# A change to a kernel

A Trainium2 kernel in raw Bass for eight cores. Each change is traced through the code before it is run; then its result is given, and at the end why.

## The inputs

From the reference program:

~~~python
kernel_name = 'mk_seq_postln_d1_jaxref_1024_7f197d'
~~~

The reference program's inputs, by name, type and shape, before any split over the cores:

~~~text
L0_attn_x: float32 [8, 2048, 1024]
L0_attn_W_qkv: float32 [3072, 1024]
L0_attn_b_qkv: float32 [3072]
L0_attn_W_gate: float32 [1024, 1024]
L0_attn_b_gate: float32 [1024]
L0_ffn_wqkv: float32 [2, 1024, 1536]
L0_ffn_q_scale: float32 [2, 64]
L0_ffn_k_scale: float32 [2, 64]
L0_ffn_wo: float32 [2, 512, 1024]
L0_ffn_ln_g: float32 [2, 1024]
L0_ffn_ln_b: float32 [2, 1024]
L0_ffn_w1: float32 [2, 1024, 5460]
L0_ffn_b1: float32 [2, 5460]
L0_ffn_w2: float32 [2, 2730, 1024]
L0_ffn_b2: float32 [2, 1024]
~~~

## The kernel

This version passes the check below. Parts that the changes do not touch are left out, as marked.

~~~python
import numpy as np
import ml_dtypes
from contextlib import ExitStack
import concourse.bass as bass
import concourse.mybir as mybir
from concourse.alu_op_type import AluOpType as OP
from concourse.bass_utils import run_bass_kernel_spmd
F32 = mybir.dt.float32
BF16 = mybir.dt.bfloat16
FP16 = mybir.dt.float16
AX = mybir.AxisListType
AF = mybir.ActivationFunctionType
BB = ml_dtypes.bfloat16
T, D, DJ = 2048, 1024, 8
NB, BT = 4, 512
XW = 16 + BT
HEADS, DH, INNER = 8, 64, 512
WIN = 512
HID = 2730
NPC = 22
TAIL = HID - 21 * 128
QK_SCALE = 8.0
NSTEP = 8
NSLOT = 5
NLOAD = 19
C_K, C_V, C_G, C_Q = 0, 8, 16, 24
C_L, C_LW = 32, 70
O_B1A, O_B1G, O_B2, O_LG, O_LB, O_KS, O_QS = 0, 22, 44, 52, 60, 68, 69
N_VEC = C_L + 2 * C_LW
SEM_NAMES = (
# ... lines 31 to 40 left out
) + tuple(f"wa_in{m}" for m in range(8))
def weave(main, side, lo=0.0, hi=1.0):
    out, n, k = [], len(main), 0
    for i, p in enumerate(main):
        out.append(p)
        f = ((i + 1) / n - lo) / (hi - lo)
        upto = len(side) if i == n - 1 else max(0, min(len(side), int(round(f * len(side)))))
        out += side[k:upto]
        k = max(k, upto)
    return out
def a0_pieces(b, m0=0, m1=DJ):
    return [("a0", b, m, x) for m in range(m0, m1) for x in "GKVQ"]
def ln_stats(kind, i):
    out = [("lq", kind, i, 0)]
    for j in range(DJ):
        if j + 1 < DJ:
            out.append(("lq", kind, i, j + 1))
        out.append(("lst", kind, i, j))
    return out + [("lch", kind, i)]
def qkv_pieces(n):
    out = []
    for c in range(DJ + 2):
        if c >= 2:
            out.append(("zn", n, c - 2))
        if c < DJ:
            out.append(("qk", n, c))
        if 1 <= c <= DJ:
            out.append(("ss", n, c - 1))
        if c % 2 == 1 and c < DJ:
            out.append(("v", n, c // 2))
        if c >= 2:
            out += [("zs", n, c - 2), ("ro", n, c - 2)]
    return out
def attn_pieces(n, fill=()):
    out, k = [], 0
    for u in range(16 + 2):
        if 1 <= u <= 16:
            out.append(("nm", n, u - 1))
        if u < 16:
            out.append(("sc", n, u))
        upto = len(fill) * (2 * u + 1) // 33
        out += fill[k:upto]
        k = max(k, upto)
        if u >= 2:
            out.append(("av", n, u - 2))
            if (u - 2) % 4 == 3:
                out.append(("ot", n, (u - 2) // 4))
        if 1 <= u <= 16:
            out.append(("tp", n, u - 1, 0))
        upto = len(fill) * (2 * u + 2) // 33
        out += fill[k:upto]
        k = max(k, upto)
        if 1 <= u <= 16:
            out.append(("tp", n, u - 1, 1))
    return out
def w1_pieces(n):
    return [("w1", n, c, x) for c in range(NPC - 1) for x in "ga"] + [("w1", n, NPC - 1, "t")]
def w2_pieces(n):
    return [("w2", n, dc, h) for dc in range(DJ) for h in range(4)]
def build_order():
    o = []
    lap = [[("lap", b, jp) for jp in range(4)] for b in range(NB)]
    wo = [[("wo", n, m) for m in range(DJ)] for n in range(NSTEP)]
    hn = [[("hn", n, h) for h in range(2)] for n in range(NSTEP)]
    for b, m in ((0, 0), (1, 0), (0, 1), (1, 1), (0, 2), (0, 3), (1, 2), (0, 4), (0, 5), (1, 3),
                 (0, 6), (0, 7)):
        o += a0_pieces(b, m, m + 1)
    o += weave(a0_pieces(1, 4, 5), ln_stats("A", 0))
    o += weave(a0_pieces(1, 5, 7), lap[0], 0.0, 0.7)
    o += weave(qkv_pieces(0), a0_pieces(1, 7) + a0_pieces(2, 0, 1)) + ln_stats("A", 1)
    o += attn_pieces(0, weave(a0_pieces(2, 1), lap[1], 0.1, 0.6))
    o += ln_stats("A", 2) + wo[0]
    q = qkv_pieces(1)
    o += weave(q, weave(a0_pieces(3, 0, 2), lap[2], 0.0, 0.4)) + ln_stats("F", 0)
    o += attn_pieces(1, weave(a0_pieces(3, 2), hn[0], 0.5, 0.9))
    for n in range(NSTEP):
        l, b = n // NB, n % NB
        side = [("hal", n)]
        if n + 1 < NSTEP:
            side += wo[n + 1]
        if l == 1 and b > 0:
            side += fin_pieces(b - 1)
        if n == 0:
            o += weave(w1_pieces(n), side + ln_stats("A", 3) + lap[3], 0.0, 0.9)
        else:
            o += weave(w1_pieces(n), side, 0.0, 0.5)
        w2 = w2_pieces(n)
        if n + 1 < NSTEP:
            o += w2[:2] + ln_stats("F", n + 1)
            w2 = w2[2:]
        if n + 2 < NSTEP:
            q = qkv_pieces(n + 2)
            q = q[:3] + [hn[n + 1][0]] + q[3:12] + [hn[n + 1][1]] + q[12:]
            o += weave(q, w2[:8])
            o += attn_pieces(n + 2, w2[8:])
        else:
            o += weave(w2, hn[n + 1] if n + 1 < NSTEP else [])
    o += fin_pieces(NB - 1)
    return o
def fin_pieces(b):
    return [("yadd", b, h) for h in range(2)] + ln_stats("Y", b) + [("yap", b, j) for j in range(DJ)]
class Prog:
    def __init__(self, nc):
        self.nc = nc
        self.st = ExitStack()
        self.order = build_order()
        self._number()
        self._declare_dram()
        self._alloc()
        self.S = {n: self.st.enter_context(nc.semaphore(n)) for n in SEM_NAMES}
    def _number(self):
        self.F, self.RB, self.SQ = {}, {}, {}
        self.LQ, self.LAP, self.HC, self.NAP = {}, {}, {}, {}
        self.AI = {}
        filled = sq = lq = ap = halo = 0
        attn = False
        banks = [0, 1, 2]
        for p in self.order:
            k = p[0]
            attn = attn or k == "sc"
            if k == "a0":
                self.AI.setdefault(p[1:3], len(self.AI))
            if k in ("a0", "v", "wo", "w1", "tp") or (k == "w2" and p[3] == 0):
                if k == "tp":
                    r = 2
                elif k == "w1" or (k == "wo" and p[1]) or not attn:
                    r = banks[0]
                else:
                    r = next(x for x in banks if x != 2)
                banks.remove(r)
                banks.append(r)
                self.RB[p[:3] if k == "w2" else p] = r
            if k in ("a0", "lst", "qk", "ss", "zs", "v", "sc", "tp", "av", "wo", "w1") \
                    or (k == "w2" and p[3] == 3):
                filled += 1
                self.F[p] = filled
            if k in ("lq", "qk"):
                self.SQ[p] = sq % 4
                sq += 1
            if k == "lch":
                self.LQ[p[1:]] = lq
                self.LAP[p[1:]] = ap
                lq += 1
            if k in ("lap", "hn", "yap"):
                ap += 1
                self.NAP[p] = ap
            if k == "lap" and p[2] == 3 and p[1] < NB - 1:
                halo += 1
                self.HC["x1", p[1] + 1] = halo
            if k == "hal":
                n, b = p[1], p[1] % NB
                if b < NB - 1:
                    halo += 1
                    self.HC["x2", n + 1] = halo
                if 1 <= n < NB:
                    halo += 1
                    self.HC["x3", n] = halo
        for p in self.order:
            if p[0] in ("lq", "lst"):
                self.LQ[p[1:3]] = self.LQ[p[1], p[2]]
    def _declare_dram(self):
        nc = self.nc
        def inp(name, shape, dt=F32):
            return nc.dram_tensor(name, shape, dt, kind="ExternalInput").ap()
# ... lines 205 to 217 left out
        self.dout = nc.dram_tensor("outT", [D, T], F32, kind="ExternalOutput").ap()
        self.dx1 = nc.dram_tensor("x1h", [NB, 128, DJ * BT], BF16, kind="Internal").ap()
    def sb(self, name, cols, dtype=BF16):
        return self.st.enter_context(self.nc.sbuf_tensor(name, [128, cols], dtype))
    def _alloc(self):
# ... lines 223 to 225 left out
        self.WO = self.sb("WO", 4096)
        self.KT = self.sb("KT", 4 * 2 * BT, FP16)
        self.V = self.sb("V", 8 * BT)
        self.QT = self.sb("QT", 4 * BT, FP16)
        self.OT = self.QT[:].bitcast(BF16)
        self.TAB = self.sb("TAB", 4 * BT, FP16)
        self.SQB = self.sb("SQB", 4 * BT)
        self.RN = self.sb("RN", 2 * BT, F32)
        self.ZN = self.sb("ZN", BT, FP16)
        self.RA = self.sb("RA", BT, FP16)
        self.RBT = self.sb("RBT", BT, FP16)
        self.P = self.sb("P", 2 * 1280)
        self.PT = self.sb("PT", 2 * 1280)
        self.MASK = self.sb("MASK", 256)
        self.NM = self.sb("NM", 4, F32)
        self.DEN = self.sb("DEN", 4, F32)
        self.RC = self.sb("RC", 2, F32)
        self.V1 = self.sb("V1", BT, F32)
        self.R = self.sb("R", BT, F32)
        self.MR = self.sb("MR", BT, F32)
        self.RH = self.sb("RH", BT)
        self.MRH = self.sb("MRH", BT)
        self.TMP = self.sb("TMP", 2 * BT, F32)
        self.SB = self.sb("SB", DJ * BT)
        self.OB = self.SB[:].bitcast(F32)
        self.HN = self.sb("HN", DJ * BT)
        self.GT = self.sb("GT", 2 * BT)
        self.KV = self.sb("KV", BT, F32)[:]
        self.CS = self.sb("CS", BT, F32)[:]
        self.E = self.sb("E", BT, F32)[:]
        self.T1, self.T2 = self.sb("T1", BT)[:], self.sb("T2", BT)[:]
        self.KB, self.GS = self.GT[:, 0:512], self.GT[:, 512:1024]
        self.VEC = self.sb("VEC", N_VEC, F32)
        self.GB = self.sb("GB", 8, F32)
        self.QS = self.sb("QS", 2, F32)
        self.CAR = self.sb("CAR", 8, F32)
        self.CST = self.sb("CST", 4, F32)
        self.ONEM = self.sb("ONEM", 128)
        self.BD = self.sb("BD", 128)
        self.EYE = self.sb("EYE", 128)
        self.SW = self.sb("SW", 128, FP16)
        ps = self.st.enter_context(self.nc.psum_tensor("pR", [128, 3 * 512], F32))
        self.pS = self.st.enter_context(self.nc.psum_tensor("pS", [128, 2048], F32))
        self.pO = self.st.enter_context(self.nc.psum_tensor("pO", [128, 512], F32))
        self.ring = [ps[:, 512 * k:512 * (k + 1)] for k in range(3)]
        self.pT = ps[:, 1024:1536].bitcast(BF16)
        self.XTv = self.XT[:].rearrange("p (j b n) -> p j b n", j=DJ, b=NB)
    def x(self, j, b, shift=0):
        o = (j * NB + b) * XW + 16 - shift
        return self.XT[:, o:o + BT]
    def xs(self, j, b):
        return self.x(j, b, 1 if j >= 4 else 0)
    def xj(self, j0, j1, b, shift=0):
        return self.XTv[:, j0:j1, b, 16 - shift:XW - shift]
    def slot(self, i):
        return self.WA[:, 4096 * (i % NSLOT):4096 * (i % NSLOT + 1)]
    def hg(self, c):
        o = 4096 * NSLOT + 512 * c
        return self.WA[:, o:o + 512]
    def sbank(self, k):
        return self.pS[:, 512 * k:512 * (k + 1)]
    def vec(self, l, o):
        c = C_L + C_LW * l + o
        return self.VEC[:, c:c + 1]
    def kt(self, g, slot, lo, hi):
        o = (g * 2 + slot) * BT
        return self.KT[:, o + lo:o + hi]
    def asum(self, b):
        return self.HN if b == 1 else self.SB
    def lsrc(self, kind, i, j):
        if kind == "A":
            return self.asum(i)[:, BT * j:BT * (j + 1)]
        if kind == "F":
            return self.xs(j, i % NB)
        return self.x(j, i)
    @staticmethod
    def window(n, t):
        return (4 - t if n % NB else 0), t + 1
    def pe(self, e):
        S, F = self.S, self.F
# ... lines 306 to 308 left out
        for p in self.order:
# ... lines 310 to 350 left out
            elif k == "qk":
                _, n, c = p
                l, b = n // NB, n % NB
                if c == 0:
                    if l == 0:
                        e.wait_ge(S["l_ap"], self.NAP["lap", b, 3])
                        e.wait_ge(S["wqkv_in"], 48)
                        e.wait_ge(S["prep"], 6)
                        if b:
                            e.wait_ge(S["halo"], self.HC["x1", b])
                    else:
                        e.wait_ge(S["x3"], 8 * (b + 1))
                        e.wait_ge(S["wqkv_in"], 96)
                        if b:
                            e.wait_ge(S["halo"], self.HC["x3", b])
                    if n_sc:
                        e.wait_ge(S["p_exp"], 2 * n_sc)
# ... lines 368 to 445 left out
            elif k == "tp":
                _, n, u, hd = p
                U = 16 * n + u
# ... lines 449 to 456 left out
            elif k == "av":
                _, n, u = p
                g, t = u // 4, u % 4
                U = 16 * n + u
# ... lines 461 to 481 left out
            elif k == "wo":
# ... lines 483 to 489 left out
                ins.then_inc(S["filled"], 1)
                free[r] = ("x2", 8 * n + m + 1)
            elif k == "w1":
                _, n, c, x = p
                i = NLOAD * n + c // 2
# ... lines 495 to 498 left out
                for j in range(DJ):
                    if c == 0 and x == "g":
                        e.wait_ge(S["hn"], 8 * n + j + 1)
                    ins = e.matmul(bank[0:wd, :],
                                   self.slot(i)[:, w0 + 128 * j:w0 + 128 * j + wd],
# ... lines 504 to 506 left out
                free[r] = ("gelu" if x == "g" else "hg", NPC * n + c + 1)
            elif k == "w2":
                _, n, dc, h = p
                i = NLOAD * n + 11 + dc
# ... lines 511 to 522 left out
                if h == 3:
                    ins.then_inc(S["filled"], 1)
                    free[r] = ("x3", 8 * n + dc + 1)
    def act(self, e):
        S, F = self.S, self.F
# ... lines 528 to 530 left out
        for p in self.order:
# ... lines 532 to 538 left out
                             bias=self.VEC[:, C_K + p[2]:C_K + p[2] + 1]).then_inc(S["k_sb"], 1)
            elif k == "a0" and p[3] == "G":
                i = self.AI[p[1], p[2]]
                e.wait_ge(S["filled"], F[p])
                if i:
                    e.wait_ge(S["gate"], i)
                e.activation(self.E, self.ring[self.RB[p]], AF.Relu,
                             bias=self.GB[:, p[2]:p[2] + 1]).then_inc(S["g_lin"], 1)
                e.wait_ge(S["g_lin"], i + 1)
                e.activation(self.E, self.E, AF.Exp, bias=self.CST[:, 0:1],
                             scale=-1.0).then_inc(S["g_exp"], 1)
                e.wait_ge(S["g_exp"], i + 1)
                e.activation(self.E, self.E, AF.Ln, bias=self.CST[:, 1:2]).then_inc(S["g_ln"], 1)
                e.wait_ge(S["g_ln"], i + 1)
                if i:
                    e.wait_ge(S["gated"], i)
                e.activation(self.GS, self.E, AF.Exp, scale=-1.0).then_inc(S["gate"], 1)
            elif k == "lq":
                _, kind, i, j = p
                q = self.LQ[kind, i]
                if kind == "A":
                    e.wait_ge(S["s_sum"], self.AI[i, j] + 1)
                elif kind == "F":
                    e.wait_ge(S["x2"], 8 * i + j + 1)
                    if j == 4 and i % NB:
                        e.wait_ge(S["halo"], self.HC["x2", i])
                else:
                    e.wait_ge(S["y_add"], 2 * i + j // 4 + 1)
                s = self.SQ[p]
                if sq_user[s]:
                    e.wait_ge(S["filled"], sq_user[s])
                e.activation(self.SQB[:, BT * s:BT * (s + 1)], self.lsrc(kind, i, j),
                             AF.Square).then_inc(S["l_sq"], 1)
                sq_user[s] = F["lst", kind, i, j]
            elif k == "lch":
                _, kind, i = p
                q = self.LQ[kind, i]
                e.wait_ge(S["filled"], F["lst", kind, i, DJ - 1])
                if q:
                    e.wait_ge(S["l_rs"], q)
                e.activation(self.V1[:], self.sbank(2), AF.Square).then_inc(S["l_m2"], 1)
                e.wait_ge(S["l_var"], q + 1)
                e.activation(self.V1[:], self.V1[:], AF.Ln).then_inc(S["l_ln"], 1)
                e.wait_ge(S["l_ln"], q + 1)
                if self.LAP[kind, i]:
                    e.wait_ge(S["l_ap"], self.LAP[kind, i])
                e.activation(self.RH[:] if kind == "F" else self.R[:], self.V1[:], AF.Exp,
                             scale=-0.5).then_inc(S["l_rs"], 1)
            elif k == "qk":
                _, n, c = p
                s = self.SQ[p]
                e.wait_ge(S["filled"], F[p])
                if sq_user[s]:
                    e.wait_ge(S["filled"], sq_user[s])
                e.activation(self.SQB[:, BT * s:BT * (s + 1)], self.sbank(c % 3),
# ... lines 594 to 611 left out
            elif k == "sc":
                _, n, u = p
                U = 16 * n + u
# ... lines 615 to 624 left out
            elif k == "tp" and p[3] == 1:
                _, n, u, _ = p
                U = 16 * n + u
# ... lines 628 to 631 left out
            elif k == "ot":
                _, n, g = p
                e.wait_ge(S["filled"], F["av", n, 4 * g + 3])
                e.copy(self.OT[:, BT * g:BT * (g + 1)], self.pO[:]).then_inc(S["o_sb"], 1)
            elif k == "w1" and p[3] != "a":
                _, n, c, x = p
                m = NPC * n + c
# ... lines 639 to 641 left out
                else:
                    e.wait_ge(S["s_sum"], 32)
                lo, wd = (0, 128) if x == "g" else (64, TAIL)
                g0 = BT * (m % 2)
# ... lines 646 to 648 left out
    def dve(self, e):
        S, F = self.S, self.F
        halo = 0
        e.wait_ge(S["const_in"], 96)
        e.tensor_scalar(self.GB[:], self.VEC[:, C_G:C_G + 8], 80.0, None,
                        op0=OP.add).then_inc(S["prep"], 1)
        for l in range(2):
            e.tensor_scalar_mul(self.QS[:, l:l + 1], self.vec(l, O_QS),
# ... lines 657 to 662 left out
        for p in self.order:
            k = p[0]
            if k == "a0" and p[3] == "V":
# ... lines 666 to 671 left out
                e.scalar_tensor_tensor(self.KV, self.ring[self.RB[p]],
                                       self.VEC[:, C_V + m:C_V + m + 1], self.KB,
                                       op0=OP.add, op1=OP.mult).then_inc(S["kv"], 1)
                e.wait_ge(S["kv"], i + 1)
                if i:
# ... lines 677 to 679 left out
                e.tensor_tensor_scan(self.CS, self.CST[:, 1:2].broadcast_to((128, BT)), self.KV,
                                     self.CAR[:, m:m + 1] if b else 0.0,
                                     op0=OP.mult, op1=OP.add).then_inc(S["cum"], 1)
                e.wait_ge(S["cum"], i + 1)
                e.tensor_copy(self.CAR[:, m:m + 1], self.CS[:, BT - 1:BT]).then_inc(S["carry"], 1)
            elif k == "a0" and p[3] == "Q":
                _, b, m, _ = p
# ... lines 687 to 691 left out
                e.scalar_tensor_tensor(self.T1, self.ring[self.RB[p]],
                                       self.VEC[:, C_Q + m:C_Q + m + 1], self.CS,
                                       op0=OP.add, op1=OP.mult).then_inc(S["t1"], 1)
            elif k == "lch":
                _, kind, i = p
                q = self.LQ[kind, i]
                e.wait_ge(S["l_m2"], q + 1)
                e.scalar_tensor_tensor(self.V1[:], self.sbank(3), 1e-5, self.V1[:],
                                       op0=OP.add, op1=OP.subtract).then_inc(S["l_var"], 1)
                e.wait_ge(S["l_rs"], q + 1)
                if self.LAP[kind, i]:
                    e.wait_ge(S["l_ap"], self.LAP[kind, i])
                if kind == "F":
                    e.tensor_tensor(self.MRH[:], self.sbank(2), self.RH[:],
                                    op=OP.mult).then_inc(S["l_mr"], 1)
                else:
                    e.tensor_tensor(self.MR[:], self.sbank(2), self.R[:],
                                    op=OP.mult).then_inc(S["l_mr"], 1)
            elif k == "lap":
                _, b, jp = p
                a = self.NAP[p]
                tmp = self.TMP[:].rearrange("p (j n) -> p j n", j=2)
                if a > 1:
                    e.wait_ge(S["l_ap"], a - 1)
                e.tensor_tensor(tmp, self.asum(b)[:].rearrange("p (j n) -> p j n", j=DJ)[:, 2 * jp:2 * jp + 2, :],
                                self.R[:].unsqueeze(1).broadcast_to((128, 2, BT)),
                                op=OP.mult).then_inc(S["l_mul"], 1)
                e.wait_ge(S["l_mul"], a)
                e.wait_ge(S["l_mr"], self.LQ["A", b] + 1)
                e.tensor_tensor(self.xj(2 * jp, 2 * jp + 2, b), tmp,
                                self.MR[:].unsqueeze(1).broadcast_to((128, 2, BT)),
                                op=OP.subtract).then_inc(S["l_ap"], 1)
                if jp == 3 and b < NB - 1:
                    e.wait_ge(S["l_ap"], a)
                    e.tensor_copy(self.XTv[:, 4:8, b + 1, 15:16],
                                  self.XTv[:, 4:8, b, XW - 1:XW]).then_inc(S["halo"], 1)
                    halo += 1
            elif k == "hn":
# ... lines 730 to 733 left out
                if n == 0:
                    e.wait_ge(S["l_ap"], self.NAP["lap", 1, 3])
                else:
                    e.wait_ge(S["filled"], F["w1", n - 1, NPC - 1, "t"])
                e.wait_ge(S["x2"], 8 * n + 8)
                if h and b:
                    e.wait_ge(S["halo"], self.HC["x2", n])
                e.tensor_tensor(half, self.xj(4 * h, 4 * h + 4, b, h),
                                self.RH[:].unsqueeze(1).broadcast_to((128, 4, BT)),
                                op=OP.mult).then_inc(S["l_mul"], 1)
                e.wait_ge(S["l_mul"], a)
                e.wait_ge(S["l_mr"], self.LQ["F", n] + 1)
                e.tensor_tensor(half, half, self.MRH[:].unsqueeze(1).broadcast_to((128, 4, BT)),
                                op=OP.subtract).then_inc(S["l_ap"], 1)
                e.wait_ge(S["l_ap"], a)
                for j in range(4 * h, 4 * h + 4):
                    hj = self.HN[:, BT * j:BT * (j + 1)]
                    e.tensor_scalar(hj, hj, self.vec(l, O_LG + j), self.vec(l, O_LB + j),
                                    op0=OP.mult, op1=OP.add).then_inc(S["hn"], 1)
            elif k == "zn":
                _, n, c = p
# ... lines 755 to 759 left out
                e.scalar_tensor_tensor(self.ZN[:], self.sbank(c % 3), scale,
                                       self.RN[:, BT * (c % 2):BT * (c % 2 + 1)],
                                       op0=OP.mult, op1=OP.mult).then_inc(S["zn"], 1)
                e.wait_ge(S["zn"], m + 1)
                if c == 0:
                    e.wait_ge(S["tab_in"], 16 * (n + 1))
                o = BT * (2 if c % 2 == 0 else 0)
                e.tensor_tensor(self.RA[:], self.ZN[:], self.TAB[:, o:o + BT],
                                op=OP.mult).then_inc(S["rot_a"], 1)
            elif k == "ro":
                _, n, c = p
# ... lines 771 to 776 left out
                e.tensor_tensor(self.RBT[:], self.pO[:], self.TAB[:, o:o + BT],
                                op=OP.mult).then_inc(S["rot_b"], 1)
                e.wait_ge(S["rot_a"], m + 1)
                e.wait_ge(S["rot_b"], m + 1)
                dst = self.kt(g, n % 2, 0, BT) if c % 2 == 0 else self.QT[:, BT * g:BT * (g + 1)]
                e.tensor_tensor(dst, self.RA[:], self.RBT[:], op=OP.add).then_inc(S["roped"], 1)
            elif k == "sc":
                _, n, u = p
                U = 16 * n + u
                w = 128 * sum(self.window(n, u % 4))
                for hd in range(2):
# ... lines 788 to 792 left out
                    e.tensor_reduce(self.NM[:, cc:cc + 1], self.pS[:, 1024 * hd:1024 * hd + w],
                                    axis=AX.X, op=OP.min).then_inc(S["s_min"], 1)
            elif k == "nm":
                _, n, u = p
                U = 16 * n + u
# ... lines 798 to 804 left out
                for hd in range(2):
                    o = 1280 * (U % 2) + w * hd
                    e.tensor_scalar(self.P[:, o:o + w], self.P[:, o:o + w], self.RC[:, hd:hd + 1],
                                    None, op0=OP.mult).then_inc(S["p_norm"], 1)
            elif k == "tp" and p[3] == 0:
                _, n, u, _ = p
                U = 16 * n + u
# ... lines 812 to 815 left out
            elif k == "wo":
# ... lines 817 to 819 left out
                if m == 0:
                    if l == 0:
                        e.wait_ge(S["l_ap"], self.NAP["lap", b, 3])
                        e.wait_ge(S[f"x1_st{b}"], 16)
                        if b < NB - 1:
                            e.wait_ge(S["halo"], self.HC["x1", b + 1])
                    else:
                        e.wait_ge(S["x3"], 8 * (b + 1))
                        if b < NB - 1:
                            e.wait_ge(S["halo"], self.HC["x3", b + 1])
                e.tensor_tensor(self.x(m, b), self.ring[self.RB[p]], self.x(m, b),
                                op=OP.add).then_inc(S["x2"], 1)
            elif k == "hal":
                _, n = p
                b = n % NB
                e.wait_ge(S["halo"], halo)
                if b < NB - 1:
                    e.wait_ge(S["filled"], max(F["qk", n + 1, 7], F["v", n + 1, 3]))
                    e.wait_ge(S["x2"], 8 * n + 8)
                    e.tensor_copy(self.XTv[:, 4:8, b + 1, 15:16],
                                  self.XTv[:, 4:8, b, XW - 1:XW]).then_inc(S["halo"], 1)
                    halo += 1
                if 1 <= n < NB:
                    e.wait_ge(S["l_ap"], self.NAP["hn", n, 1])
                    e.wait_ge(S["x3"], 8 * n)
                    e.tensor_copy(self.XTv[:, 4:8, n, 15:16],
                                  self.XTv[:, 4:8, n - 1, XW - 1:XW]).then_inc(S["halo"], 1)
                    halo += 1
            elif k == "w1" and p[3] != "g":
                _, n, c, x = p
                m = NPC * n + c
                wd = 128 if x == "a" else TAIL
                g0 = BT * (m % 2)
                e.wait_ge(S["filled"], F[p])
                e.wait_ge(S["gelu"], m + 1)
                e.scalar_tensor_tensor(self.hg(c)[0:wd, :], self.ring[self.RB[p]][0:wd, :],
                                       self.vec(n // NB, O_B1A + c)[0:wd, :],
                                       self.GT[0:wd, g0:g0 + BT],
                                       op0=OP.add, op1=OP.mult).then_inc(S["hg"], 1)
            elif k == "w2" and p[3] == 3:
                _, n, dc, _ = p
                b = n % NB
                e.wait_ge(S["filled"], F[p])
                if dc == 0:
                    e.wait_ge(S["x2"], 8 * n + 8)
                    if b < NB - 1:
                        e.wait_ge(S["halo"], self.HC["x2", n + 1])
                xt = self.x(dc, b)
                e.scalar_tensor_tensor(xt, self.ring[self.RB[p[:3]]], self.vec(n // NB, O_B2 + dc), xt,
                                       op0=OP.add, op1=OP.add).then_inc(S["x3"], 1)
            elif k == "yadd":
                _, b, h = p
                if h == 0:
                    e.wait_ge(S["x3"], 8 * (NB + b + 1))
                    e.wait_ge(S["x1_ld"], 16 * (b + 1))
                xv = self.xj(4 * h, 4 * h + 4, b)
                e.tensor_tensor(xv, xv, self.SB[:, 2048 * h:2048 * (h + 1)].rearrange(
                    "p (j n) -> p j n", j=4), op=OP.add).then_inc(S["y_add"], 1)
            elif k == "yap":
                _, b, j = p
                a = self.NAP[p]
                u = 2 * b + j // 4
                tmp = self.TMP[:, BT * (j % 2):BT * (j % 2 + 1)]
                e.wait_ge(S["l_ap"], a - 1)
                e.wait_ge(S["y_add"], 2 * b + 2)
                e.tensor_tensor(tmp, self.x(j, b), self.R[:], op=OP.mult).then_inc(S["l_mul"], 1)
                e.wait_ge(S["l_mul"], a)
                e.wait_ge(S["l_mr"], self.LQ["Y", b] + 1)
                if u:
                    e.wait_ge(S[f"out_st{j % 4}"], 16 * u)
                e.tensor_tensor(self.OB[:, BT * (j % 4):BT * (j % 4 + 1)], tmp, self.MR[:],
                                op=OP.subtract).then_inc(S["l_ap"], 1)
    def pool(self, e):
        S, F = self.S, self.F
        def x_load(b):
            e.dma_start(out=self.xj(0, DJ, b),
                        in_=self.dx[b].rearrange("p (j n) -> p j n", j=DJ)).then_inc(S[f"x_in{b}"], 16)
        def wqkv_load(l):
            for c in range(3):
                e.dma_start(out=self.WQKV[:, 4096 * c:4096 * (c + 1)],
                            in_=self.dwqkv[l][:, 4096 * c:4096 * (c + 1)]).then_inc(S["wqkv_in"], 16)
        def slot_load(i):
            n, q = i // NLOAD, i % NLOAD
            l, sem = n // NB, S[f"slot_in{i % NSLOT}"]
            if q < 11:
                w = 4096 if q < 10 else 3072
                e.dma_start(out=self.slot(i)[:, 0:w], in_=self.dw1[l, q][:, 0:w]).then_inc(sem, 16)
            else:
                e.dma_start(out=self.slot(i)[:, 0:128 * NPC],
                            in_=self.dw2[l, q - 11]).then_inc(sem, 16)
        def wa_load(m, lo, hi, sem):
            e.dma_start(out=self.WA[:, 4096 * m + lo:4096 * m + hi],
                        in_=self.dwa[m][:, lo:hi]).then_inc(S[sem], 16)
        wa_load(0, 2048, 3072, "wa_in0")
        for j0, sem in ((0, "x_in0"), (4, "x_in0b")):
            e.dma_start(out=self.xj(j0, j0 + 4, 0),
                        in_=self.dx[0][:, BT * j0:BT * (j0 + 4)].rearrange(
                            "p (j n) -> p j n", j=4)).then_inc(S[sem], 16)
# ... lines 918 to 926 left out
        for p in self.order:
            k = p[0]
            if k == "a0" and p[3] == "Q":
# ... lines 930 to 933 left out
                if i:
                    e.wait_ge(S["s_sum"], i)
                e.tensor_tensor(self.T2, self.T1, self.GS, op=OP.mult).then_inc(S["gated"], 1)
                e.wait_ge(S["gated"], i + 1)
                if b > 1:
                    e.wait_ge(S["l_ap"], self.NAP["lap", 2 * b - 4, m // 2])
                e.tensor_tensor(self.asum(b)[:, BT * m:BT * (m + 1)], self.T2, self.x(m, b),
                                op=OP.add).then_inc(S["s_sum"], 1)
                if b == NB - 1 and m < NSLOT:
                    e.wait_ge(S["filled"], F[p])
                    slot_load(m)
            elif k == "w1" and ((p[2] % 2 == 1 and p[3] == "a") or p[3] == "t"):
                e.wait_ge(S["filled"], F[p])
                i = NLOAD * p[1] + p[2] // 2 + NSLOT
                if i < NLOAD * NSTEP:
                    slot_load(i)
            elif k == "w2" and p[3] == 3:
                if p[1] == 2 and p[2] == 0:
                    e.wait_ge(S["filled"], F["wo", 3, 7])
                    e.dma_start(out=self.WO[:], in_=self.dwo[1]).then_inc(S["wo_in"], 16)
                e.wait_ge(S["filled"], F[p])
                i = NLOAD * p[1] + 11 + p[2] + NSLOT
                if i < NLOAD * NSTEP:
                    slot_load(i)
            elif k == "sc" and p[1] == 3 and p[2] == 0:
                e.wait_ge(S["filled"], max(F["qk", 3, 7], F["v", 3, 3]))
                wqkv_load(1)
    def sp(self, e):
        S = self.S
        def x1_load(b):
            e.dma_start(out=self.SB[:], in_=self.dx1[b]).then_inc(S["x1_ld"], 16)
        e.dma_start(out=self.VEC[:], in_=self.dvec).then_inc(S["const_in"], 16)
        e.dma_start(out=self.ONEM[:], in_=self.dones).then_inc(S["const_in"], 16)
        e.dma_start(out=self.BD[:], in_=self.dbd).then_inc(S["const_in"], 16)
        e.dma_start(out=self.EYE[:], in_=self.deye).then_inc(S["const_in"], 16)
        e.dma_start(out=self.SW[:], in_=self.dsw).then_inc(S["const_in"], 16)
        e.dma_start(out=self.MASK[:], in_=self.dmask).then_inc(S["const_in"], 16)
        e.dma_start(out=self.TAB[:], in_=self.dtab[0]).then_inc(S["tab_in"], 16)
        for p in self.order:
            k = p[0]
            if k == "lap" and p[2] == 3:
                b = p[1]
                e.wait_ge(S["l_ap"], self.NAP[p])
                e.dma_start(out=self.dx1[b].rearrange("p (j n) -> p j n", j=DJ),
                            in_=self.xj(0, DJ, b)).then_inc(S[f"x1_st{b}"], 16)
            elif k == "ro" and p[2] == 7 and p[1] + 1 < NSTEP:
                n = p[1] + 1
                e.wait_ge(S["roped"], 8 * n)
                e.dma_start(out=self.TAB[:], in_=self.dtab[n % NB]).then_inc(S["tab_in"], 16)
            elif k == "w2" and p[1] >= NB and p[2] == 0 and p[3] == 0:
                b = p[1] - NB
                e.wait_ge(S[f"x1_st{b}"], 16)
                if b == 0:
                    e.wait_ge(S["l_ap"], self.NAP["lap", NB - 1, 3])
                else:
                    for s in range(4):
                        e.wait_ge(S[f"out_st{s}"], 32 * b)
                x1_load(b)
            elif k == "yap":
                _, b, j = p
                e.wait_ge(S["l_ap"], self.NAP[p])
                e.dma_start(out=self.dout[128 * j:128 * (j + 1), BT * b:BT * (b + 1)],
                            in_=self.OB[:, BT * (j % 4):BT * (j % 4 + 1)]
                            ).then_inc(S[f"out_st{j % 4}"], 16)
        for s in range(4):
            e.wait_ge(S[f"out_st{s}"], 32 * NB)
        e.nop()
    def build(self):
        with self.nc.Block() as blk:
            blk.sync(self.sp)
            blk.gpsimd(self.pool)
            blk.tensor(self.pe)
            blk.vector(self.dve)
            blk.scalar(self.act)
        self.st.close()
def make_consts():
    c = {}
    q, k = np.arange(128)[:, None], np.arange(128)[None, :]
    bad = np.concatenate([k < q, k > q], axis=1)
    c["mask"] = np.where(bad, 1e30, 0.0).astype(np.float32).astype(BB)
    c["eye"] = np.eye(128, dtype=np.float32).astype(BB)
    c["onem"] = np.full((128, 128), 1.0 / D, np.float32).astype(BB)
    a = np.arange(128)
    c["bd"] = (a[:, None] // 64 == a[None, :] // 64).astype(np.float32).astype(BB)
# ... lines 1018 to 1030 left out
    c["rope"] = np.ascontiguousarray(
        tabs.reshape(128, 4, NB, BT).transpose(2, 0, 1, 3).reshape(NB, 128, 4 * BT)).astype(np.float16)
    return c
def build_and_run(in_maps):
    nc = bass.Bass("TRN2", target_bir_lowering=False, dynamic_dma_scratch_size=8192)
    Prog(nc).build()
    return run_bass_kernel_spmd(nc, in_maps, core_ids=list(range(len(in_maps))))
def make_in_maps(L0_attn_x, L0_attn_W_qkv, L0_attn_b_qkv, L0_attn_W_gate, L0_attn_b_gate,
                 L0_ffn_wqkv, L0_ffn_q_scale, L0_ffn_k_scale, L0_ffn_wo, L0_ffn_ln_g,
# ... lines 1040 to 1051 left out
    wo = np.ascontiguousarray(
        np.asarray(L0_ffn_wo).reshape(2, 4, 128, D).transpose(0, 2, 1, 3).reshape(2, 128, 4096))
    w1 = np.asarray(L0_ffn_w1).reshape(2, DJ, 128, 2 * HID).transpose(0, 2, 1, 3)
    w1h = np.zeros((2, 22, 128, 2, DJ, 128), f)
    for c in range(21):
        w1h[:, c, :, 0] = w1[..., HID + 128 * c:HID + 128 * (c + 1)]
        w1h[:, c, :, 1] = w1[..., 128 * c:128 * (c + 1)]
    w1h[:, 21, :, 0, :, 0:TAIL] = w1[..., 2688:HID]
    w1h[:, 21, :, 0, :, 64:64 + TAIL] = w1[..., HID + 2688:]
    w1h = np.ascontiguousarray(
        w1h.reshape(2, 11, 2, 128, 2048).transpose(0, 1, 3, 2, 4).reshape(2, 11, 128, 4096))
    w2 = np.zeros((2, NPC * 128, D), f)
    w2[:, :HID] = np.asarray(L0_ffn_w2)
    w2h = np.ascontiguousarray(
        w2.reshape(2, NPC, 128, DJ, 128).transpose(0, 3, 2, 1, 4).reshape(2, DJ, 128, NPC * 128))
# ... lines 1067 to 1070 left out
    for l in range(2):
# ... lines 1072 to 1079 left out
        v[:, O_KS] = np.tile(np.asarray(L0_ffn_k_scale)[l], 2)
        v[:, O_QS] = np.tile(np.asarray(L0_ffn_q_scale)[l], 2)
# ... lines 1082 to 1086 left out
def kernel(**inputs):
    in_maps = make_in_maps(**inputs)
    res = build_and_run(in_maps)
    return np.stack([np.asarray(r["outT"]).T for r in res.results])
~~~

## The check

Each version is built for the chip and then run in the instruction-level simulator with its race detector on. The run must end, and the outputs must be finite and agree with the reference within bounds. A version can fail by a data race, a semaphore race, a deadlock, NaN or inf, wrong values, a read of memory that it has not written, or a refusal by the build. The simulator fills memory that was never written with NaN and refuses most reads of bytes that still belong to an earlier tile.

## Change 1, to the kernel above

~~~diff
--- before.py
+++ after.py
@@ -118,12 +118,17 @@
         side = [("hal", n)]
         if n + 1 < NSTEP:
             side += wo[n + 1]
-        if l == 1 and b > 0:
-            side += fin_pieces(b - 1)
+        m = weave(w1_pieces(n), side, 0.0, 0.5)
         if n == 0:
-            o += weave(w1_pieces(n), side + ln_stats("A", 3) + lap[3], 0.0, 0.9)
-        else:
-            o += weave(w1_pieces(n), side, 0.0, 0.5)
+            m = weave(m, ln_stats("A", 3) + lap[3], 0.5, 0.9)
+        elif 1 <= b <= 2 and l == 1:
+            m = weave(m, ln_stats("Y", b - 1), 0.0, 0.3)
+            m = weave(m, [("yap", b - 1, j) for j in range(DJ)], 0.35, 0.95)
+        elif n == NSTEP - 1:
+            m = weave(m, [("yap", b - 1, j) for j in range(DJ)], 0.05, 0.7)
+        if l == 1:
+            m = weave(m, [("yadd", b, h) for h in range(2)], 0.5, 0.95)
+        o += m
         w2 = w2_pieces(n)
         if n + 1 < NSTEP:
             o += w2[:2] + ln_stats("F", n + 1)
@@ -134,11 +139,17 @@
             o += weave(q, w2[:8])
             o += attn_pieces(n + 2, w2[8:])
         else:
-            o += weave(w2, hn[n + 1] if n + 1 < NSTEP else [])
-    o += fin_pieces(NB - 1)
+            for p in w2:
+                o.append(p)
+                if n + 1 < NSTEP and p[3] == 1 and p[2] in (1, 2):
+                    o.append(hn[n + 1][p[2] - 1])
+                if p[3] == 3:
+                    o.append(("lq", "Y", b, p[2]))
+                elif p[3] == 2 and p[2]:
+                    o.append(("lst", "Y", b, p[2] - 1))
+            o += [("lst", "Y", b, DJ - 1), ("lch", "Y", b)]
+    o += [("yap", NB - 1, j) for j in range(DJ)]
     return o
-def fin_pieces(b):
-    return [("yadd", b, h) for h in range(2)] + ln_stats("Y", b) + [("yap", b, j) for j in range(DJ)]
 class Prog:
     def __init__(self, nc):
         self.nc = nc
@@ -250,10 +261,10 @@
         self.OB = self.SB[:].bitcast(F32)
         self.HN = self.sb("HN", DJ * BT)
         self.GT = self.sb("GT", 2 * BT)
-        self.KV = self.sb("KV", BT, F32)[:]
-        self.CS = self.sb("CS", BT, F32)[:]
-        self.E = self.sb("E", BT, F32)[:]
-        self.T1, self.T2 = self.sb("T1", BT)[:], self.sb("T2", BT)[:]
+        self.X1 = self.sb("X1", DJ * BT)
+        f = self.X1[:].bitcast(F32)
+        self.KV, self.CS, self.E = f[:, 0:512], f[:, 512:1024], f[:, 1024:1536]
+        self.T1, self.T2 = self.X1[:, 3072:3584], self.X1[:, 3584:4096]
         self.KB, self.GS = self.GT[:, 0:512], self.GT[:, 512:1024]
         self.VEC = self.sb("VEC", N_VEC, F32)
         self.GB = self.sb("GB", 8, F32)
@@ -563,7 +574,7 @@
                     if j == 4 and i % NB:
                         e.wait_ge(S["halo"], self.HC["x2", i])
                 else:
-                    e.wait_ge(S["y_add"], 2 * i + j // 4 + 1)
+                    e.wait_ge(S["x3"], 8 * (NB + i) + j + 1)
                 s = self.SQ[p]
                 if sq_user[s]:
                     e.wait_ge(S["filled"], sq_user[s])
@@ -862,6 +873,8 @@
                 e.wait_ge(S["filled"], F[p])
                 if dc == 0:
                     e.wait_ge(S["x2"], 8 * n + 8)
+                    if n >= NB:
+                        e.wait_ge(S["y_add"], 2 * b + 2)
                     if b < NB - 1:
                         e.wait_ge(S["halo"], self.HC["x2", n + 1])
                 xt = self.x(dc, b)
@@ -870,24 +883,27 @@
             elif k == "yadd":
                 _, b, h = p
                 if h == 0:
-                    e.wait_ge(S["x3"], 8 * (NB + b + 1))
+                    e.wait_ge(S["l_ap"], self.NAP["hn", NB + b, 1])
                     e.wait_ge(S["x1_ld"], 16 * (b + 1))
+                    if b < NB - 1:
+                        e.wait_ge(S["halo"], self.HC["x2", NB + b + 1])
                 xv = self.xj(4 * h, 4 * h + 4, b)
-                e.tensor_tensor(xv, xv, self.SB[:, 2048 * h:2048 * (h + 1)].rearrange(
+                e.tensor_tensor(xv, xv, self.X1[:, 2048 * h:2048 * (h + 1)].rearrange(
                     "p (j n) -> p j n", j=4), op=OP.add).then_inc(S["y_add"], 1)
             elif k == "yap":
                 _, b, j = p
                 a = self.NAP[p]
                 u = 2 * b + j // 4
-                tmp = self.TMP[:, BT * (j % 2):BT * (j % 2 + 1)]
-                e.wait_ge(S["l_ap"], a - 1)
-                e.wait_ge(S["y_add"], 2 * b + 2)
-                e.tensor_tensor(tmp, self.x(j, b), self.R[:], op=OP.mult).then_inc(S["l_mul"], 1)
+                for jj in ((0, 1) if j == 0 else (j + 1,) if j + 1 < DJ else ()):
+                    e.wait_ge(S["l_ap"], a - 1)
+                    e.tensor_tensor(self.TMP[:, BT * (jj % 2):BT * (jj % 2 + 1)], self.x(jj, b),
+                                    self.R[:], op=OP.mult).then_inc(S["l_mul"], 1)
                 e.wait_ge(S["l_mul"], a)
                 e.wait_ge(S["l_mr"], self.LQ["Y", b] + 1)
                 if u:
                     e.wait_ge(S[f"out_st{j % 4}"], 16 * u)
-                e.tensor_tensor(self.OB[:, BT * (j % 4):BT * (j % 4 + 1)], tmp, self.MR[:],
+                e.tensor_tensor(self.OB[:, BT * (j % 4):BT * (j % 4 + 1)],
+                                self.TMP[:, BT * (j % 2):BT * (j % 2 + 1)], self.MR[:],
                                 op=OP.subtract).then_inc(S["l_ap"], 1)
     def pool(self, e):
         S, F = self.S, self.F
@@ -961,7 +977,7 @@
     def sp(self, e):
         S = self.S
         def x1_load(b):
-            e.dma_start(out=self.SB[:], in_=self.dx1[b]).then_inc(S["x1_ld"], 16)
+            e.dma_start(out=self.X1[:], in_=self.dx1[b]).then_inc(S["x1_ld"], 16)
         e.dma_start(out=self.VEC[:], in_=self.dvec).then_inc(S["const_in"], 16)
         e.dma_start(out=self.ONEM[:], in_=self.dones).then_inc(S["const_in"], 16)
         e.dma_start(out=self.BD[:], in_=self.dbd).then_inc(S["const_in"], 16)
@@ -980,14 +996,13 @@
                 n = p[1] + 1
                 e.wait_ge(S["roped"], 8 * n)
                 e.dma_start(out=self.TAB[:], in_=self.dtab[n % NB]).then_inc(S["tab_in"], 16)
-            elif k == "w2" and p[1] >= NB and p[2] == 0 and p[3] == 0:
+            elif k == "w1" and p[1] >= NB and p[2] == 0 and p[3] == "g":
                 b = p[1] - NB
                 e.wait_ge(S[f"x1_st{b}"], 16)
                 if b == 0:
-                    e.wait_ge(S["l_ap"], self.NAP["lap", NB - 1, 3])
+                    e.wait_ge(S["s_sum"], 32)
                 else:
-                    for s in range(4):
-                        e.wait_ge(S[f"out_st{s}"], 32 * b)
+                    e.wait_ge(S["y_add"], 2 * b)
                 x1_load(b)
             elif k == "yap":
                 _, b, j = p
~~~

### Trace

1. Diff by hunk.
   - `build_order`, w1 part: `fin_pieces` leaves `side`. Nested `weave` calls place `ln_stats("Y", b-1)` and the `yap` pieces for n=5 and 6, `yap` alone for n=7, and `yadd` for n=4..7.
   - `build_order`, w2 part: for n=6 and 7, `lq`/`lst`/`lch` of Y sit inside the w2 loop, and the last `yap` pieces follow.
   - `_alloc`: a new X1 of 4096 bf16 columns takes over KV, CS, E, T1 and T2 as views.
   - `act`, `lq` Y: waits on `x3` instead of `y_add`.
   - `dve`, w2: a new wait on `y_add`.
   - `dve`, `yadd`: waits on `l_ap`, `x1_ld` and `halo`, and reads X1.
   - `dve`, `yap`: multiplies run one piece ahead, and the `y_add` wait is gone.
   - `sp`: `x1_load` fills X1, moves to w1(n,0,"g"), and waits on `s_sum` or `y_add`.

2. X1 layout. As fp32, X1 has 2048 columns: KV 0:512, CS 512:1024, E 1024:1536, which are bf16 columns 0:3072. T1 is 3072:3584 and T2 is 3584:4096, so the views are disjoint. The old separate buffers took 3·2048 + 2·1024 = 8192 bytes per partition and X1 takes 4096·2 = 8192. Space does not change.

3. Can the first `x1_load(0)` overwrite live gate data? It waits `S["s_sum"], 32`. The 32nd `s_sum` follows the last read of T2, which follows T1, GS and CS through `gated` and `t1`. E was read by the Exp that increments `gate`, and KV by the scan before `cum`. The `carry` copy reads CS ahead of that `t1` on VectorE, whose queue the Trainium skill describes as strict FIFO, and SP has by then also passed `roped` waits on much later VectorE work. For b>0, `S["y_add"], 2 * b` covers both readers of the previous contents. This closes.

4. Does `yadd` change x too early? For n=4, b=0 it waits `self.NAP["hn", NB + b, 1]`, so `hn` of n=4 has read x, and the F squares preceded that through `l_mr`. The halo copy from block 0's last column is covered by `S["halo"], self.HC["x2", NB + b + 1]`. The w2 add then waits `S["y_add"], 2 * b + 2`. The sum is x + x1 + ffn in another order, and x is bf16 either way. Nothing fails here.

5. `yap` counts, taking the pieces alone. At j=0 the loop runs jj=0 and 1; at j=1..6 it runs jj=j+1; at j=7 none. That makes 8 multiplies for 8 `l_ap` increments. TMP half (j+1)%2 was last read by the subtract of j-1, covered by `S["l_ap"], a - 1`. `l_mul` runs one ahead only between the first and last `yap` of a block, so an `hn` or `lap` in between would break it. Neither kind is placed in w1(5), w1(6) or w1(7). The counts agree.

6. The removed waits leave `self.R[:]` to be guarded only by program order: VectorE's `lch` for Y has `S["l_rs"], q + 1`. So every `yap` must come after its `lch` in the order. Does the nested weave ensure that? Take n=5.
   - `w1_pieces(5)` has 21·2+1 = 43 pieces.
   - `side` is `hal` plus `wo[6]`: 1+8 = 9.
   - The first `m` has 52 pieces.

7. Second weave: main 52, side `ln_stats("Y", 0)`, which is 8 `lq` + 8 `lst` + 1 `lch` = 17, with lo 0.0 and hi 0.3. After main piece k, `upto` = min(17, round(k/15.6·17)).
   - k=13 gives round(14.17) = 14, so list position 27.
   - k=14 gives round(15.26) = 15.
   - k=15 gives round(16.35) = 16, position 31.
   - k=16 gives 17, so `lch` is at position 16+17 = 33.
   The new `m` has 69 pieces, and `lch` stands at 33/69 = 0.478 of it, not at 0.3.

8. Third weave: main 69, side of 8 `yap` pieces, lo 0.35, hi 0.95. `upto` = round((k/69 − 0.35)/0.6·8).
   - k=26: (0.3768−0.35)·13.33 = 0.36, rounds to 0.
   - k=27: (0.3913−0.35)·13.33 = 0.55, rounds to 1, so `yap` j=0 enters after position 27.
   - k=32: (0.4638−0.35)·13.33 = 1.52, rounds to 2, so `yap` j=1 enters as well.
   - k=33 is `lch`.
   Two `yap` pieces of block 0 therefore precede their own `lch`. The later `yadd` weave keeps relative order.

9. What does VectorE do at that `yap` j=0? It waits `S["l_ap"], a - 1`, which the earlier `hn` pieces satisfy, and issues two multiplies with the old R. `S["l_mul"], a` is met. Then comes `e.wait_ge(S["l_mr"], self.LQ["Y", b] + 1)`. Earlier `lch` pieces are A0..A3 and F0..F5, ten in all, so `LQ["Y", 0]` is 10 and the wait asks for 11. Each printed `l_mr` increment is in VectorE's `lch` branch, one per `lch`. The eleventh is Y0's own, later in the same VectorE program. VectorE blocks on itself.

10. Could another fault come before this one? The multiplies read x(0,0) and x(1,0), written by VectorE's `x3` adds of n=4. By position 27, `lst` j=0..5 have gone by on TensorE, each after a Square that waited on `x3`, and VectorE's nearby w1 and `wo` pieces wait on TensorE's progress. Those reads are ordered. ACT's new R would come in `lch` Y, which waits `self.LAP["Y", 0]`, a count that now includes the two stuck `yap` pieces. ACT therefore never writes R beneath the multiplies, and no race arises there.

11. Remaining places. n=6 has the same lengths (43+9, 17, 8), so the same inversion. For n=7 the Y2 statistics lie in w2(6), before w1(7), and block 3's `lch` precedes its `yap` pieces. In w2(6), `ln_stats("F", 7)` ends before `lq` Y begins. The PE lines for `lst` are left out and do not affect the finding.

12. X1 reuse and early `yadd` are covered by printed waits. The woven order for n=5 is fixed at build and puts `yap` j=0 six list places ahead of the `lch` that makes its `l_mr` value. That is certain on every schedule: VectorE is forecast to wait for ever at `l_mr` ≥ 11, with the other engines stalling behind it.

Verdict before the run: it deadlocks (chance of passing: 3 in 100).

### Result

The version deadlocked.

~~~text
DeadlockException: Deadlock detected!
simulate(): machine quiescent with 5 timeline(s) still parked — deadlock:
  Core 0: DVE waits for an instruction of its own.
  Core 0: DVE is stuck at I-16813 (EventSemaphore, just before kernel.py:905): l_mr (Sem134) is 10 and must be >= 11. DVE I-16829 (TensorTensor, kernel.py:719) would add 1, but comes 16 instructions after this wait, on the same engine; 5 more instructions would add to it.
  Core 0: PL is stuck at I-594 (EventSemaphore, just before kernel.py:922): filled (Sem117) is 1178 and must be >= 1179. PE I-10793 (Matmult, kernel.py:513) would add 1, but comes 8 instructions after I-10785, where PE is stuck; 285 more instructions would add to it.
  Core 0: ACT is stuck at I-20091 (EventSemaphore, just before kernel.py:592): l_var (Sem131) is 10 and must be >= 11. DVE I-16826 (TensorScalarPtr, kernel.py:710) would add 1, but comes 13 instructions after I-16813, where DVE is stuck; 5 more instructions would add to it.
  Core 0: SP is stuck at I-81 (EventSemaphore, just before kernel.py:1010): l_ap (Sem136) is 28 and must be >= 29. DVE I-16814 (TensorTensor, kernel.py:905) would add 1, but comes 1 instruction after I-16813, where DVE is stuck; 35 more instructions would add to it.
  Core 0: PE is stuck at I-10785 (EventSemaphore, just before kernel.py:513): hg (Sem160) is 114 and must be >= 115. DVE I-16817 (TensorScalarPtr, kernel.py:866) would add 1, but comes 4 instructions after I-16813, where DVE is stuck; 61 more instructions would add to it.
~~~

## Trying a fix

Steps 7 to 9 hold the fault: VectorE stops with `l_mr` at 10, needing 11, and the increment stands 16 instructions later on VectorE. `yap` must follow `lch`. Raising the lower bound from 0.35 to 0.5 mends n=5 and n=6 and leaves the early statistics in place.

~~~diff
--- before.py
+++ after.py
@@ -124,5 +124,5 @@
         elif 1 <= b <= 2 and l == 1:
             m = weave(m, ln_stats("Y", b - 1), 0.0, 0.3)
-            m = weave(m, [("yap", b - 1, j) for j in range(DJ)], 0.35, 0.95)
+            m = weave(m, [("yap", b - 1, j) for j in range(DJ)], 0.5, 0.95)
         elif n == NSTEP - 1:
             m = weave(m, [("yap", b - 1, j) for j in range(DJ)], 0.05, 0.7)
~~~

Of 69 pieces, `lch` is number 33. With lower bound 0.5, the first `yap` enters after piece 37: piece 36 gives 0.39 and piece 37 gives 0.64. So `l_mr`, `l_rs` and the removed `y_add` wait are covered by the preceding `lch`, for n=5 and n=6 alike. Counts and space stay equal. The risk is a fault in the unexercised w2(6) and w2(7) statistics or X1 reuse, whose left-out PE waits cannot be read. Chance of passing: 88 in 100.

The patched version passed the check.

The run confirms that every wait is met once `yap` starts after piece 37. It tests neither the skill's account of VectorE nor any hunk alone, and the patched version was not run on a chip. The patch cures the fault and keeps the change; it gives up the earlier start of `yap`. The bound 0.5 has been worked out for these lengths only: one side list for statistics and `yap` would fix the order for any.

## Why change 1 failed

The deciding rule comes from the code and the message: one engine's program cannot pass a wait that only its own later instruction meets. Before the change `fin_pieces` kept `lch` ahead of `yap` in one side list, whose order `weave` preserves. The Trainium skill gives VectorE a strict FIFO queue and lists unsatisfiable waits as a cause of hangs, so a chip would hang too (not run).

The trace in hindsight. The forecast was right, and by the true cause. Steps 6 to 9 decided it, and their sums and roundings hold. Three remarks are wrong without changing the forecast. Step 1 puts all of `lq`, `lst` and `lch` of Y inside the w2 loop for n=6 and 7; the last `lst` and the `lch` are appended after that loop. Step 6 says that the removed waits leave `self.R[:]` guarded only by program order, but the removed `y_add` wait covered x, and `R` was guarded by program order alone before the change too. Step 12 puts `yap` j=0 six list places ahead of `lch`; in the woven list they stand at 28 and 35, which is seven. Step 10's claim that ACT cannot write the new R first agrees with ACT stuck at `l_var`, before that write. Step 12's stall of the other engines is confirmed. The patched version has the same X1 views, `yadd` pieces and run-ahead multiplies, so the doubts closed in steps 3, 4 and 5 raised no fault in the simulator. Step 11 names the left-out PE lines but does not rest on them.

To carry over. When pieces that depend on each other are woven into one order by separate calls, compute their positions after each call, since a fraction refers to the lengthened list; where an engine waits for a count that only its own instructions can supply, check that the increments it needs precede the wait.
